# Routed-token row staging deepened from two buffers to three, with one scatter semaphore per buffer

A Trainium2 kernel in raw Bass, reviewed for correctness before it was run.

## The reference

~~~python
import numpy as np
import jax
import jax.numpy as jnp
def _softmax(x, axis=-1):
    return jax.nn.softmax(x, axis=axis)
def _gelu(x):
    return jax.nn.gelu(x, approximate=True)
def _silu(x):
    return jax.nn.silu(x)
def _sigmoid(x):
    return jax.nn.sigmoid(x)
def _layernorm(x, axis=-1, eps=1e-05):
    m = jnp.mean(x, axis=axis, keepdims=True)
    v = jnp.var(x, axis=axis, keepdims=True)
    return (x - m) / jnp.sqrt(v + eps)
def _scatter_add(tgt, idx, src, axis=0):
    return tgt.at[idx].add(src)
def _segment_sum(src, seg, n):
    return jax.ops.segment_sum(src, seg, n)
kernel_name = 'mk_xattn_ffn_d1_seqx_r8_934b3d'
def setup_inputs(seed: int=0):
    np.random.seed(seed)
    _w = jnp.asarray
    def _rec_inputs():
        import jax
        import jax.numpy as jnp
        _rk = jax.random.key(seed)
        x = -0.0002928 + 1 * jax.random.normal(jax.random.fold_in(_rk, 1), (64, 64, 128), jnp.float32)
        _lenS = 64 - jax.random.randint(jax.random.fold_in(_rk, 7), (64,), 0, max(1, 64 // 4) + 1, jnp.int32)
        _lenS2 = 64 - jax.random.randint(jax.random.fold_in(_rk, 8), (64,), 0, max(1, 64 // 4) + 1, jnp.int32)
        _ctx_1024P = jax.random.normal(jax.random.fold_in(_rk, 11), (64, 16, 128), jnp.float32)
        _ctx_1024c = jax.random.dirichlet(jax.random.fold_in(_rk, 511), 0.3 * jnp.ones((16,), jnp.float32), (64, 64))
        _ctx_1024t = jnp.einsum('bsk,bkd->bsd', _ctx_1024c, _ctx_1024P)
        _ctx_1024t = _ctx_1024t * jax.lax.rsqrt(jnp.mean(jnp.square(_ctx_1024t)) + 1e-12) * 0.953939
        ctx_1024 = -1.39393e-06 + 0.999914 * (_ctx_1024t + 0.3 * jax.random.normal(jax.random.fold_in(_rk, 611), (64, 64, 128), jnp.float32))
        return (x, ctx_1024)
    x, ctx_1024 = _rec_inputs()
    def _L0_xattn_setup():
        import jax, jax.numpy as jnp
        import numpy as np
        import math
        D_MODEL = 128
        N_HEADS = 16
        HEAD_DIM = D_MODEL // N_HEADS
        WINDOW = 64
        B, S = (2, 256)
        def _window_mask(seq_len: int, w: int) -> jnp.ndarray:
            idx = jnp.arange(seq_len)
            return jnp.abs(idx[:, None] - idx[None, :]) <= w
        key = jax.random.key(seed)
        ks = jax.random.split(key, 11)
        s = 1.0 / math.sqrt(D_MODEL)
        return {'query': jax.random.normal(ks[0], (B, S, D_MODEL), jnp.float32), 'key': jax.random.normal(ks[1], (B, S, D_MODEL), jnp.float32), 'value': jax.random.normal(ks[2], (B, S, D_MODEL), jnp.float32), 'Wq': jax.random.normal(ks[3], (D_MODEL, D_MODEL), jnp.float32) * s, 'bq': jnp.zeros((D_MODEL,), jnp.float32), 'Wk': jax.random.normal(ks[4], (D_MODEL, D_MODEL), jnp.float32) * s, 'bk': jnp.zeros((D_MODEL,), jnp.float32), 'Wv': jax.random.normal(ks[5], (D_MODEL, D_MODEL), jnp.float32) * s, 'bv': jnp.zeros((D_MODEL,), jnp.float32), 'Wo': jax.random.normal(ks[6], (D_MODEL, D_MODEL), jnp.float32) * s, 'bo': jnp.zeros((D_MODEL,), jnp.float32)}
    _L0_xattn_all = _L0_xattn_setup()
    _L0_xattn_in = {k: v for k, v in _L0_xattn_all.items() if k in ('Wq', 'bq', 'Wk', 'bk', 'Wv', 'bv', 'Wo', 'bo')}
    del _L0_xattn_all
    def _L0_ffn_setup():
        import jax, jax.numpy as jnp
        import numpy as np
        D_MODEL = 128
        EXPERT_DIM = 256
        N_EXPERTS = 8
        LN_EPS = 1e-05
        def _bit_quant(W):
            scale = jnp.clip(jnp.mean(jnp.abs(W), axis=-1, keepdims=True), 1e-05, None)
            w_q = jnp.clip(jnp.round(W / scale), -1.0, 1.0) * scale
            return W + jax.lax.stop_gradient(w_q - W)
        key = jax.random.key(seed)
        ks = jax.random.split(key, 7)
        x = jax.random.normal(ks[0], (4, 256, D_MODEL), dtype=jnp.float32)
        shared_w1 = jax.random.normal(ks[1], (EXPERT_DIM, D_MODEL), dtype=jnp.float32) / np.sqrt(EXPERT_DIM)
        shared_w2 = jax.random.normal(ks[2], (D_MODEL, EXPERT_DIM), dtype=jnp.float32) / np.sqrt(D_MODEL)
        expert_w1 = jax.random.normal(ks[3], (N_EXPERTS, EXPERT_DIM, D_MODEL), dtype=jnp.float32) / np.sqrt(EXPERT_DIM)
        expert_w2 = jax.random.normal(ks[4], (N_EXPERTS, D_MODEL, EXPERT_DIM), dtype=jnp.float32) / np.sqrt(D_MODEL)
        router_w = 0.02 * jax.random.normal(ks[5], (N_EXPERTS, D_MODEL), dtype=jnp.float32)
        ln_gamma = jnp.ones((D_MODEL,), dtype=jnp.float32)
        ln_beta = jnp.zeros((D_MODEL,), dtype=jnp.float32)
        return {'x': x, 'shared_w1': shared_w1, 'shared_w2': shared_w2, 'expert_w1': expert_w1, 'expert_w2': expert_w2, 'router_w': router_w, 'ln_gamma': ln_gamma, 'ln_beta': ln_beta}
    _L0_ffn_all = _L0_ffn_setup()
    _L0_ffn_in = {k: v for k, v in _L0_ffn_all.items() if k in ('shared_w1', 'shared_w2', 'expert_w1', 'expert_w2', 'router_w', 'ln_gamma', 'ln_beta')}
    del _L0_ffn_all
    return {'x': x, 'ctx_1024': ctx_1024, 'L0_xattn_Wq': _L0_xattn_in['Wq'], 'L0_xattn_bq': _L0_xattn_in['bq'], 'L0_xattn_Wk': _L0_xattn_in['Wk'], 'L0_xattn_bk': _L0_xattn_in['bk'], 'L0_xattn_Wv': _L0_xattn_in['Wv'], 'L0_xattn_bv': _L0_xattn_in['bv'], 'L0_xattn_Wo': _L0_xattn_in['Wo'], 'L0_xattn_bo': _L0_xattn_in['bo'], 'L0_ffn_shared_w1': _L0_ffn_in['shared_w1'], 'L0_ffn_shared_w2': _L0_ffn_in['shared_w2'], 'L0_ffn_expert_w1': _L0_ffn_in['expert_w1'], 'L0_ffn_expert_w2': _L0_ffn_in['expert_w2'], 'L0_ffn_router_w': _L0_ffn_in['router_w'], 'L0_ffn_ln_gamma': _L0_ffn_in['ln_gamma'], 'L0_ffn_ln_beta': _L0_ffn_in['ln_beta']}
def reference(x, ctx_1024, L0_xattn_Wq, L0_xattn_bq, L0_xattn_Wk, L0_xattn_bk, L0_xattn_Wv, L0_xattn_bv, L0_xattn_Wo, L0_xattn_bo, L0_ffn_shared_w1, L0_ffn_shared_w2, L0_ffn_expert_w1, L0_ffn_expert_w2, L0_ffn_router_w, L0_ffn_ln_gamma, L0_ffn_ln_beta):
    import jax
    import jax.numpy as jnp
    def _L0_xattn_ref(query, key, value, Wq, bq, Wk, bk, Wv, bv, Wo, bo):
        import jax, jax.numpy as jnp
        import numpy as np
        import math
        D_MODEL = 128
        N_HEADS = 16
        HEAD_DIM = D_MODEL // N_HEADS
        WINDOW = 64
        B, S = (2, 256)
        def _window_mask(seq_len: int, w: int) -> jnp.ndarray:
            idx = jnp.arange(seq_len)
            return jnp.abs(idx[:, None] - idx[None, :]) <= w
        b, s, _ = query.shape
        Q = (query @ Wq.T + bq).reshape(b, s, N_HEADS, HEAD_DIM).transpose(0, 2, 1, 3)
        K = (key @ Wk.T + bk).reshape(b, s, N_HEADS, HEAD_DIM).transpose(0, 2, 1, 3)
        V = (value @ Wv.T + bv).reshape(b, s, N_HEADS, HEAD_DIM).transpose(0, 2, 1, 3)
        scale = 1.0 / math.sqrt(HEAD_DIM)
        scores = jnp.einsum('bhqd,bhkd->bhqk', Q, K) * scale
        mask = _window_mask(s, WINDOW)
        scores = jnp.where(mask[None, None], scores, jnp.float32(-jnp.inf))
        attn = jax.nn.softmax(scores, axis=-1)
        out = jnp.einsum('bhqk,bhkd->bhqd', attn, V)
        out = out.transpose(0, 2, 1, 3).reshape(b, s, D_MODEL)
        return out @ Wo.T + bo
    def _L0_ffn_ref(x, shared_w1, shared_w2, expert_w1, expert_w2, router_w, ln_gamma, ln_beta):
        import jax, jax.numpy as jnp
        import numpy as np
        D_MODEL = 128
        EXPERT_DIM = 256
        N_EXPERTS = 8
        LN_EPS = 1e-05
        def _bit_quant(W):
            scale = jnp.clip(jnp.mean(jnp.abs(W), axis=-1, keepdims=True), 1e-05, None)
            w_q = jnp.clip(jnp.round(W / scale), -1.0, 1.0) * scale
            return W + jax.lax.stop_gradient(w_q - W)
        mu = jnp.mean(x, axis=-1, keepdims=True)
        var = jnp.mean(jnp.square(x - mu), axis=-1, keepdims=True)
        h = (x - mu) / jnp.sqrt(var + LN_EPS) * ln_gamma + ln_beta
        sw1, sw2 = (_bit_quant(shared_w1), _bit_quant(shared_w2))
        shared_out = jax.nn.silu(jnp.einsum('btd,fd->btf', h, sw1)) @ sw2.T
        probs = jax.nn.softmax(h @ router_w.T, axis=-1)
        top_prob = jnp.max(probs, axis=-1)
        top_idx = jnp.argmax(probs, axis=-1)
        ew1, ew2 = (_bit_quant(expert_w1), _bit_quant(expert_w2))
        h1 = jax.nn.silu(jnp.einsum('btd,efd->ebtf', h, ew1))
        eo = jnp.einsum('ebtf,edf->ebtd', h1, ew2)
        gate = jax.nn.one_hot(top_idx, N_EXPERTS, dtype=h.dtype) * top_prob[..., None]
        routed_out = jnp.einsum('ebtd,bte->btd', eo, gate)
        return shared_out + routed_out
    x = x + _L0_xattn_ref(_layernorm(x, axis=-1), ctx_1024, ctx_1024, L0_xattn_Wq, L0_xattn_bq, L0_xattn_Wk, L0_xattn_bk, L0_xattn_Wv, L0_xattn_bv, L0_xattn_Wo, L0_xattn_bo)
    x = x + _L0_ffn_ref(_layernorm(x, axis=-1), L0_ffn_shared_w1, L0_ffn_shared_w2, L0_ffn_expert_w1, L0_ffn_expert_w2, L0_ffn_router_w, L0_ffn_ln_gamma, L0_ffn_ln_beta)
    return x
_drawn_inputs = setup_inputs
def setup_inputs(seed=0):
    import zlib
    import numpy as np
    out = dict(_drawn_inputs(seed))
    spreads = {'L0_xattn_bq': (0.0, 0.341),
     'L0_xattn_bk': (0.0, 0.8),
     'L0_xattn_bv': (0.0, 0.1),
     'L0_xattn_bo': (0.0, 0.1),
     'L0_ffn_ln_gamma': (1.0, 0.2),
     'L0_ffn_ln_beta': (0.0, 0.336)}
    factors = {}
    for name, (base, spread) in spreads.items():
        noise = np.random.default_rng([zlib.crc32(name.encode()), seed]).standard_normal(out[name].shape)
        drawn = base * np.exp(spread * noise) if base else spread * noise
        out[name] = jnp.asarray(drawn.astype(out[name].dtype))
    for name, factor in factors.items():
        out[name] = (out[name] * factor).astype(out[name].dtype)
    return out
~~~

## The kernel before

This version passed the check below.

Parts that the change does not touch are left out, as marked.

~~~python
from contextlib import ExitStack
import concourse.bass as bass
from concourse import mybir
ALU = mybir.AluOpType
ACT = mybir.ActivationFunctionType
X = mybir.AxisListType.X
F32 = mybir.dt.float32
F16 = mybir.dt.float16
BF16 = mybir.dt.bfloat16
I32 = mybir.dt.int32
P = 128
D = 128
S = 64
HEADS, HD = 16, 8
QUADS = HEADS // 4
TILE = 128
CH = 256
NB = CH // S
EXPERTS = 8
FE = 256
BLOCKS = EXPERTS + 1
LN_EPS = 1e-5
VW = HD + 1
LNE = 4.1588830833596715
ROW = 2 * D + 4
GATE, TOKEN = 2 * D, 2 * D + 1
def block_program(nc, x_in, ctx_in, wts_in, ffn_in, out):
    TOKENS = out.shape[0]
    NCH = TOKENS // CH
    NT = TOKENS // TILE
    LATER_SLOTS = NT - 1
    SLOTS = EXPERTS + LATER_SLOTS
    STEPS = -(-SLOTS // 2)
    FIXED = EXPERTS // 2
    ROWBUFS = 6
    NOWHERE = float(2 * TOKENS)
    SCALE = float(HD) ** -0.5
    SLOTS3 = 3
    qk_dram = nc.dram_tensor("qk_terms", (SLOTS3, 2, 4, P, CH), F16).ap()
    by_expert = nc.dram_tensor("rows_by_expert", (EXPERTS * TOKENS, ROW), F32).ap()
    with ExitStack() as stack:
        def sb(name, shape, dt=F32):
            return stack.enter_context(nc.sbuf_tensor(name, shape, dt))
        def sem(name):
            return stack.enter_context(nc.semaphore(name))
        ident = sb("ident", [P, P])
        identb = sb("identb", [P, P], BF16)
        wts = sb("wts", [P, WTS])
        wT = wts[:, 0:3 * P].rearrange("p (i c) -> p i c", i=3)
        woT = wts[:, 3 * P:4 * P]
        bo_row = wts[:, 4 * P:5 * P]
        rwT = wts[:, 5 * P:5 * P + EXPERTS]
        b_col = wts[:, 5 * P + 8:5 * P + 10]
        bv_col = wts[:, 5 * P + 10:5 * P + 11]
        ln_col = wts[:, 5 * P + 11:5 * P + 13]
        b_row = sb("b_row", [P, D])
        w_in = sb("w_in", [P, BLOCKS, 2, FE])
# ... lines 58 to 66 left out
        t2 = sb("t2", [P, BLOCKS, 2, D])
        zeros = sb("zeros", [P, ROW])
        lne = sb("lne", [P, 1])
        warm = sb("warm", [P, 1])
        x_all = sb("x_all", [P, NCH, 2, D])
        c_t = sb("c_t", [P, NCH, CH])
        x_res = sb("x_res", [P, 2, 2, D])
        stats = sb("stats", [P, 2, 6])
        mv = sb("mv", [P, 2, 2, 2])
# ... lines 76 to 79 left out
        minus_half = sb("minus_half", [P, 2])
        xn = sb("xn", [P, 2, 2, D])
        xT = sb("xT", [P, 2, CH])
        qk_hl = sb("qk_hl", [P, 2, 2, 2, CH], F16)
        q_t = sb("q_t", [P, SLOTS3, QUADS, CH], F16)
        k_t = sb("k_t", [P, SLOTS3, QUADS, NB, 4, S], F16)
        v_t = sb("v_t", [P, 2, NB, 2 * QUADS, 2, VW])
        negmax = sb("negmax", [P, 2, P], BF16)
        negmaxT = sb("negmaxT", [P, 2, P], BF16)
        sel = sb("sel", [P, HEADS // 2, 2, S], BF16)
        e_t = sb("e_t", [P, 2, 2, 4, 2, S])
        rden = sb("rden", [P, HEADS])
        attn = sb("attn", [P, 2, 2, HEADS, HD])
        attnT = sb("attnT", [P, CH])
        stats2 = sb("stats2", [P, 2, 6])
        mv2 = sb("mv2", [P, 2, 2])
        w2var = sb("w2var", [P, 2])
        rstd2 = sb("rstd2", [P, 2])
        rows = sb("rows", [P, 2, 2, ROW])
        hT32 = sb("hT32", [P, CH])
        top = sb("top", [P, 2])
        shifted = sb("shifted", [P, 2, EXPERTS])
        is_top = sb("is_top", [P, 2, EXPERTS])
        first = sb("first", [P, 2])
        onehot_b = sb("onehot_b", [P, 2, EXPERTS], BF16)
        expo = sb("expo", [P, 2, EXPERTS])
        expsum = sb("expsum", [P, 2])
        seen = sb("seen", [P, EXPERTS], BF16)
        seen2 = sb("seen2", [P, EXPERTS], BF16)
        pos8m = sb("pos8m", [P, 2, EXPERTS])
        dest = sb("dest", [P, 2, 2], I32)
        before = sb("before", [P, P], BF16)
        ones_b = sb("ones_b", [P, P], BF16)
        rank8 = sb("rank8", [P, EXPERTS])
        region8 = sb("region8", [P, EXPERTS])
        thr = sb("thr", [P, EXPERTS, NT - 1])
        tri8 = sb("tri8", [P, EXPERTS, EXPERTS])
# ... lines 117 to 140 left out
        tab = sb("tab", [1, 2, LATER_SLOTS], I32)
        in_rows = sb("in_rows", [P, ROWBUFS, 2, ROW])
        h32 = sb("h32", [P, 2, CH])
        h_hi = sb("h_hi", [P, 2, CH], F16)
# ... lines 145 to 148 left out
        o_idx_f = sb("o_idx_f", [P, 2])
        o_idx = sb("o_idx", [P, 2, 2], I32)
        banks = [stack.enter_context(nc.psum_tensor(f"bank{i}", [P, 512], F32)) for i in range(8)]
        A = banks[0:2]
        ST = banks[2:4]
        AV = banks[4]
        M0, M1, M2 = banks[5:8]
        XT = (banks[0], banks[7])
        F1 = ((banks[1], banks[2]), (banks[3], banks[4]))
        YY = (banks[5], banks[6])
        wts_loaded = sem("wts_loaded")
        ffn_w_loaded = [sem(f"ffn_w_loaded{i}") for i in range(BLOCKS)]
        x_loaded = [sem(f"x_loaded{i}") for i in range(7)]
        c_loaded = [sem(f"c_loaded{i}") for i in range(7)]
        q_stored = [sem(f"q_stored{i}") for i in range(SLOTS3)]
        k_stored = [sem(f"k_stored{i}") for i in range(SLOTS3)]
        terms_loaded = [sem(f"terms_loaded{i}") for i in range(SLOTS3)]
        region_cleared = sem("region_cleared")
        scattered = [sem("scattered0"), sem("scattered1")]
        rows_loaded = [sem("rows_loaded0"), sem("rows_loaded1")]
        rows_free = sem("rows_free")
        out_stored = [sem("out_stored0"), sem("out_stored1")]
        consts = sem("consts")
        ident_ready = sem("ident_ready")
        zeros_ready = sem("zeros_ready")
        k_zeroed = sem("k_zeroed")
        vconsts = sem("vconsts")
        bv_proj = sem("bv_proj")
        bo_ready = sem("bo_ready")
        w_abs_done = sem("w_abs_done")
        w_rows_done = sem("w_rows_done")
        w2_scaled = sem("w2_scaled")
        w_turned = sem("w_turned")
        weights_done = sem("weights_done")
        stats_done = sem("stats_done")
        rstd_done = sem("rstd_done")
        xn_ready = sem("xn_ready")
# ... lines 186 to 215 left out
        dest_done = sem("dest_done")
        row_done = sem("row_done")
        seen_done = sem("seen_done")
        carried = sem("carried")
        chain = sem("chain")
        st_chain = sem("st_chain")
        st2_chain = sem("st2_chain")
        pick_chain = sem("pick_chain")
        gate_chain = sem("gate_chain")
# ... lines 225 to 242 left out
        LATE = NCH + 2
        LATER = {2 * e - 1: e for e in range(1, BLOCKS)}
        def chunks(eng, body):
            for c in range(LATE):
                body(c, c % 2, c)
        def twos(c, r, shift):
            return (c + (shift + 2 - (r + shift) % 2)) * 8
        def uses(c):
# ... lines 251 to 253 left out
        def v_sums(hp):
            return M1[64 * hp:64 * hp + 64, 0:CH].rearrange("p (x d) -> p x d", d=HD)
        def v_part(r, hp, lo=0, hi=HD):
            return v_t[64 * hp:64 * hp + 64, r].rearrange("p b pr hp d -> p hp (b pr) d")[:, hp, :, lo:hi]
        def attn_bank(c):
            return M1 if c < NCH - 1 else ST[0]
        def y_bank(c):
            return M0 if c < NCH - 1 else ST[1]
        def has(j):
            return 0 <= j < NCH
        GROUPS = ((0, 1), (1, 4), (4, 8), (8, 10), (10, 12), (12, 14), (14, NCH))
        def group_of(k):
# ... lines 266 to 268 left out
        def landed(u):
            return sum(16 * len(tiles(w)) for w in range(u % 2, u + 1, 2))
        def steps(body):
            for u in range(STEPS):
# ... lines 273 to 275 left out
        def _(sp):
# ... lines 277 to 327 left out
            def clear_regions():
                for e in range(EXPERTS):
                    sp.dma_start(by_expert[e * TOKENS:e * TOKENS + TILE], zeros[:, :]).then_inc(region_cleared, 16)
            def body(c, r, k):
                if has(k + 3):
                    store_terms(c + 3, 0)
                    store_terms(c + 3, 1)
                if has(k + 2):
                    if k == 0:
                        sp.wait_ge(k_zeroed, 3)
                    load_terms(c + 2)
                if k == 0:
                    clear_regions()
                if k in (1, 3, 5, 7):
                    load_x(3 + k // 2)
                    load_c(3 + k // 2)
                if k % 2 == 0 and k < 2 * BLOCKS - 4:
                    load_ffn_weights(2 + k // 2)
            chunks(sp, body)
            sp.wait_ge(scattered[0], NCH * 16)
            sp.wait_ge(scattered[1], NCH * 16)
            def body(u, m, r):
                if u >= 2:
                    sp.wait_ge(h_turned, u - 1)
                    carry_waits(sp)
                sp.wait_ge(rows_free, u + 1)
                carry_waits(sp)
                if u == FIXED:
                    sp.wait_ge(tab_done, 1)
                for i in tiles(u):
                    if u < FIXED:
                        row = (2 * u + i) * TOKENS
                        rows_of = by_expert[row:row + TILE]
                    else:
                        k = 2 * (u - FIXED) + i
                        row = sp.value_load(tab[0:1, 0, k:k + 1], min_val=0, max_val=EXPERTS * TOKENS - TILE)
                        rows_of = by_expert[bass.ds(row, TILE), :]
                    sp.dma_start(in_rows[:, m, i, :], rows_of).then_inc(rows_loaded[r], 16)
            steps(body)
            for u in (STEPS - 2, STEPS - 1):
                sp.wait_ge(out_stored[u % 2], landed(u))
        @block.gpsimd
        def _(pool):
            n = [0]
# ... lines 372 to 375 left out
            words = lambda a: a.bitcast(F32)
            nc.gpsimd.memset(minus_half[:, :], -0.5)
            then(nc.gpsimd.memset(ident[:, :], 0.0))
            nc.gpsimd.affine_select(out=ident[:, :], in_=ident[:, :], compare_op=ALU.not_equal, fill=1.0,
                                    base=0, pattern=[[-1, P]], channel_multiplier=1).then_inc(ident_ready, 1)
            nc.gpsimd.memset(ones_b[:, :], 1.0)
            nc.gpsimd.memset(words(k_t[:, 0].rearrange("p q b m s -> p (q b m s)")), 0.0).then_inc(k_zeroed, 1)
            def x_scale(c, r, k):
                pool.wait_ge(stats_done, c + 1)
                if k >= 2:
                    pool.wait_ge(xn_ready, c - 1)
                nc.gpsimd.tensor_tensor(rstd[:, r], veps[:, r], minus_half[:, :], ALU.pow).then_inc(rstd_done, 1)
                pool.wait_ge(rstd_done, c * 2 + 1)
                nc.gpsimd.tensor_tensor(nmr[:, r], negmean[:, r], rstd[:, r], ALU.mult).then_inc(rstd_done, 1)
            x_scale(0, 0, 0)
            pool.wait_ge(ident_ready, 1)
            nc.gpsimd.tensor_copy(identb[:, :], ident[:, :])
            nc.gpsimd.memset(before[:, :], 1.0)
            then(nc.gpsimd.memset(words(sel[:].rearrange("p a b s -> p (a b s)")), 0.0))
            x_scale(1, 1, 1)
            pool.wait_ge(xn_ready, 2)
            nc.gpsimd.affine_select(out=sel[:], in_=sel[:], compare_op=ALU.not_equal, fill=1.0, base=0,
                                    pattern=[[-2, HEADS // 2], [-1, 2], [0, S]], channel_multiplier=1)
            nc.gpsimd.affine_select(out=before[:, :], in_=before[:, :], compare_op=ALU.is_gt, fill=0.0,
                                    base=0, pattern=[[1, P]], channel_multiplier=-1)
            x_scale(2, 0, 2)
            pool.wait_ge(xn_ready, 3)
            nc.gpsimd.memset(words(k_t[:, 1].rearrange("p q b m s -> p (q b m s)")), 0.0).then_inc(k_zeroed, 1)
            then(nc.gpsimd.memset(tri8[:], 1.0))
            nc.gpsimd.affine_select(out=tri8[:], in_=tri8[:], compare_op=ALU.is_ge, fill=0.0, base=0,
                                    pattern=[[1, EXPERTS], [-1, EXPERTS]], channel_multiplier=0)
            iotas = ((rank8[:, :], [[-1, EXPERTS]], EXPERTS, 0), (region8[:, :], [[TOKENS, EXPERTS]], 0, 0),
                     (seen[:, :], [[TOKENS // P, EXPERTS]], 0, 0),
                     (thr[:], [[0, EXPERTS], [TILE, NT - 1]], TILE, 0), (slot_no[:, :], [[1, LATER_SLOTS]], 0, 0),
                     (part_no[:, :], [[0, 1]], 0, 1))
            for o, pat, base, cm in iotas:
                last = nc.gpsimd.iota(o, pattern=pat, base=base, channel_multiplier=cm, allow_small_or_imprecise_dtypes=True)
            last.then_inc(consts, 1)
            x_scale(3, 1, 3)
            nc.gpsimd.memset(words(k_t[:, 2].rearrange("p q b m s -> p (q b m s)")), 0.0).then_inc(k_zeroed, 1)
            pool.wait_ge(bo_ready, 1)
            def scale2(c, k):
                pool.wait_ge(st2_chain, c * 4 + 4)
                nc.gpsimd.tensor_scalar(w2var[:, :], mv2[:, :, 1], 1.0 + LN_EPS, LN_EPS * LN_EPS, ALU.mult, ALU.add).then_inc(stats2_done, 1)
                pool.wait_ge(stats2_done, c + 1)
                if k >= 1:
                    pool.wait_ge(n2_done, c * 2)
                nc.gpsimd.tensor_tensor(rstd2[:, :], w2var[:, :], minus_half[:, :], ALU.pow).then_inc(rstd2_done, 1)
            def normalise2(c, r):
                pool.wait_ge(rstd2_done, c + 1)
                for i in range(2):
                    nc.gpsimd.tensor_scalar(rows[:, r, i, 0:D], rows[:, r, i, D:2 * D], mv2[:, i, 0:1], rstd2[:, i:i + 1],
                                            ALU.subtract, ALU.mult).then_inc(n2_done, 1)
            def add_seen(c, k):
                pool.wait_ge(onehot_done, c + 1)
                if k >= 1:
                    pool.wait_ge(seen_done, c)
                nc.gpsimd.tensor_tensor(seen2[:, :], seen[:, :], onehot_b[:, 0, :], ALU.add).then_inc(seen_chain, 1)
                pool.wait_ge(seen_chain, c + 1)
                pool.wait_ge(pos_done, c + 1)
                nc.gpsimd.tensor_tensor(seen[:, :], seen2[:, :], onehot_b[:, 1, :], ALU.add).then_inc(seen_done, 1)
            def number_tokens(c, r, k):
                if k == 0:
                    pool.wait_ge(vconsts, 2)
                if k >= 2:
                    pool.wait_ge(scattered[r], twos(c, r, -2) * 2)
                nc.gpsimd.iota(rows[:, r, :, TOKEN], pattern=[[TILE, 2]], base=c * CH, channel_multiplier=1,
                               allow_small_or_imprecise_dtypes=True).then_inc(token_done, 1)
            def scatter(c, r, k):
                pool.wait_ge(dest_done, c + 1)
                if k == 0:
                    pool.wait_ge(region_cleared, EXPERTS * 16)
                pool.wait_ge(row_done, c + 1)
                pool.wait_ge(n2_done, (c + 1) * 2)
                pool.wait_ge(token_done, c + 1)
                carry_waits(pool)
                for i in range(2):
                    nc.gpsimd.indirect_dma_start(by_expert, bass.IndirectOffsetOnAxis(ap=dest[:, r, i:i + 1], axis=0),
                                                 rows[:, r, i, :], None).then_inc(scattered[r], 16)
            def body(c, r, k):
                if has(k + 4):
                    x_scale(c + 4, r, k + 4)
                if has(k - 2) and k < NCH + 1:
                    add_seen(c - 2, k - 2)
                if has(k - 1):
                    if k >= 3:
                        pool.wait_ge(x2_done, c - 2)
                    nc.gpsimd.tensor_tensor(x_res[:, 1 - r], x_all[:, c - 1], b_row[:, :].unsqueeze(1).to_broadcast([P, 2, D]),
                                            ALU.add).then_inc(res_ready, 1)
                if has(k - 1):
                    scale2(c - 1, k - 1)
                    normalise2(c - 1, 1 - r)
                if has(k - 2):
                    number_tokens(c - 2, r, k - 2)
                    scatter(c - 2, r, k - 2)
            chunks(pool, body)
            def store_rows(u, m, r):
# ... lines 473 to 475 left out
                for i in tiles(u):
                    nc.gpsimd.indirect_dma_start(out, bass.IndirectOffsetOnAxis(ap=o_idx[:, r, i:i + 1], axis=0),
                                                 o_rows[:, r, i, :], None, bounds_check=TOKENS - 1,
                                                 oob_is_err=False).then_inc(out_stored[r], 16)
            pool.sem_inc(rows_free, ROWBUFS)
            steps(store_rows)
        @block.tensor
        def _(pe):
            mm, tr = nc.tensor.matmul, nc.tensor.transpose
            def turn_x(c, r, k):
                pe.wait_ge(xn_ready, c + 1)
                if k >= 5:
                    pe.wait_ge(x2_done, c - 4)
                for i in range(2):
                    last = tr(M0[:, i * P:(i + 1) * P], xn[:, r, i, :], ident[:, :])
                last.then_inc(x_turned, 1)
            def proj_q(c, r):
                pe.wait_ge(xT_ready, c + 1)
                mm(M0[:, 0:CH], wT[:, 0, :], xT[:, r, :], start=True, stop=True).then_inc(q_proj, 1)
            def proj_k(c, k, before_it):
                pe.wait_ge(c_loaded[group_of(k)], 16)
                before_it()
                mm(M1[:, 0:CH], wT[:, 1, :], c_t[:, c], start=True, stop=True).then_inc(k_proj, 1)
            def proj_v(c, before_it):
                before_it()
                for b in range(NB):
                    src = c_t[:, c, b * S:(b + 1) * S]
                    for hp in range(2):
                        last = mm(M1[64 * hp:64 * hp + 64, b * 64:(b + 1) * 64], src, wT[:, 2, 64 * hp:64 * hp + 64], start=True, stop=True,
                                  skip_group_check=True)
                last.then_inc(v_proj, 1)
            def scores_a(T, i, hh):
# ... lines 508 to 511 left out
                for b in range(2):
                    for q in (2 * hh, 2 * hh + 1):
                        t0 = i * TILE + b * S
                        last = mm(A[hh][b * S:(b + 1) * S, (q % 2) * 256:(q % 2 + 1) * 256],
                                  q_t[:, s, q, t0:t0 + S], k_t[:, s, q, 2 * i + b].rearrange("p m s -> p (m s)"), start=True, stop=True,
                                  skip_group_check=True)
                last.then_inc(a_done[hh], 1)
            def turn_negmax(T, i, before_it):
                before_it()
                for hh in range(2):
                    pe.wait_ge(max_done[hh], T + 1)
                tr(M2[:, :].bitcast(BF16)[:, 0:P], negmax[:, i, :], identb[:, :]).then_inc(negmax_turned, 1)
            def scores_st(T, i, hh):
                s = T // 2 % SLOTS3
# ... lines 526 to 528 left out
                for pr in range(4):
# ... lines 530 to 533 left out
                    for b in range(2):
                        t0 = i * TILE + b * S
                        last = mm(ST[hh][:, pr * 128 + b * S:pr * 128 + (b + 1) * S],
                                  k_t[:, s, q, 2 * i + b, m:m + 2, :].rearrange("p m s -> p (m s)"), q_t[:, s, q, t0:t0 + S],
# ... lines 538 to 549 left out
                last.then_inc(av_done, 1)
            def turn_attn(c, r, before_it):
                pe.wait_ge(attn_done, (c + 1) * 2)
                before_it()
                carry_waits(pe)
                for i in range(2):
                    last = tr(attn_bank(c)[:, i * P:(i + 1) * P], attn[:, r, i].rearrange("p a b -> p (a b)"), ident[:, :])
                last.then_inc(attn_turned, 1)
            def proj_o(c, before_it):
                pe.wait_ge(attnT_ready, c + 1)
                before_it()
                for i in range(2):
                    last = mm(y_bank(c)[:, i * P:(i + 1) * P], attnT[:, i * P:(i + 1) * P], woT[:, :], start=True, stop=True)
                last.then_inc(y_done, 1)
            def turn_n2(c, r, before_it):
                pe.wait_ge(n2_done, (c + 1) * 2)
                before_it()
                for i in range(2):
                    last = tr(M1[:, i * P:(i + 1) * P], rows[:, r, i, 0:D], ident[:, :])
                last.then_inc(n2_turned, 1)
            def route(c, before_it):
                pe.wait_ge(hT_ready, c + 1)
                before_it()
                for i in range(2):
                    last = mm(M2[:, i * EXPERTS:(i + 1) * EXPERTS], hT32[:, i * TILE:(i + 1) * TILE], rwT[:, :],
                              start=True, stop=True)
                last.then_inc(logits_done, 1)
            def count(c, k, before_it):
                pe.wait_ge(onehot_done, c + 1)
                if k >= 3:
                    pe.wait_ge(seen_done, c)
                before_it()
                mm(M2[:, 0:EXPERTS], before[:, :], onehot_b[:, 0, :], start=True, stop=False)
                mm(M2[:, 0:EXPERTS], ones_b[:, :], seen[:, :], start=False, stop=True)
                mm(M2[:, EXPERTS:2 * EXPERTS], before[:, :], onehot_b[:, 1, :], start=True, stop=False)
                mm(M2[:, EXPERTS:2 * EXPERTS], ones_b[:, :], onehot_b[:, 0, :], start=False, stop=False)
                mm(M2[:, EXPERTS:2 * EXPERTS], ones_b[:, :], seen[:, :], start=False, stop=True).then_inc(pos_done, 1)
            nothing = lambda: None
            def turn_weights(e, bank):
                j = e % 2
                pe.wait_ge(w_rows_done, e + 1)
                pe.wait_ge(w2_scaled, e + 1)
                for n in range(2):
                    tr(bank[:, FE:FE + FE // 2].bitcast(BF16)[:, n * P:(n + 1) * P], w1_rows[:, j, n * P:(n + 1) * P], identb[:, :])
                for n in range(2):
                    last = tr(bank[:, n * D:(n + 1) * D], w2_rows[:, j, n * P:(n + 1) * P], ident[:, :])
                last.then_inc(w_turned, 1)
            def warm_up(times):
# ... lines 598 to 624 left out
            def body(c, r, k):
                if k == NCH:
                    if k - 1 in LATER:
                        pe.wait_ge(weights_done, LATER[k - 1] + 1)
# ... lines 629 to 636 left out
                    return
                if k == NCH + 1:
                    turn_n2(c - 2, r, lambda: pe.wait_ge(hT_ready, c - 2))
                    route(c - 2, lambda: pe.wait_ge(dest_done, c - 2))
# ... lines 641 to 760 left out
        def _(act):
# ... lines 762 to 798 left out
            def k_hi(c, r, k):
# ... lines 800 to 802 left out
                if k >= 2:
                    act.wait_ge(k_stored[(c - 2) % SLOTS3], uses(c - 2) * 2)
                fn(qk_hl[:, r, 1, 0, :], M1[:, 0:CH], ACT.Identity, bias=b_col[:, 1:2]).then_inc(k_hi_done, 1)
            def keep_v(c, r, k):
                act.wait_ge(v_proj, c + 1)
# ... lines 808 to 825 left out
            def keep_hT(c):
                act.wait_ge(n2_turned, c + 1)
                fn(hT32[:, :], M1[:, 0:CH], ACT.Identity, bias=ln_col[:, 1:2], scale=ln_col[:, 0:1]).then_inc(hT_ready, 1)
            lne_col = lne[:, 0:1]
            act.wait_ge(zeros_ready, 1)
# ... lines 831 to 849 left out
            def body(c, r, k):
# ... lines 851 to 858 left out
                if has(k):
                    exponentials(c * 2, 0, 2 * k, 1)
                if k == NCH:
                    keep_attnT(c - 1)
                if has(k - 2):
# ... lines 864 to 871 left out
                if has(k):
                    keep_negmaxT(c * 2 + 1, 1, k)
                if has(k - 1) and k < NCH:
                    keep_attnT(c - 1)
                if has(k + 4):
# ... lines 877 to 888 left out
            def keep_h(u, r):
                w = len(tiles(u)) * TILE
                act.wait_ge(h_turned, u + 1)
                if u >= 2:
# ... lines 893 to 902 left out
            def silus(u, r, experts):
                w = len(tiles(u)) * TILE
                act.wait_ge(f1_done, u * 2 + 1)
                if u >= 2:
# ... lines 907 to 911 left out
                for i, e in enumerate(experts):
                    for c in range(2):
                        last = fn(g32[:, r, 1, c, i * TILE:(i + 1) * TILE], F1[r][1][:, c * CH + i * TILE:c * CH + (i + 1) * TILE],
                                  ACT.Silu, scale=scale_of(e, c))
                last.then_inc(g32_done, 1)
# ... lines 917 to 925 left out
        def _(dve):
# ... lines 927 to 934 left out
            v.memset(lne[:, :], LNE)
            v.memset(rows[:, :, :, 2 * D:ROW], 0.0)
            v.memset(negmax[:], 0.0)
            then(v.memset(v_t[:], 0.0))
# ... lines 939 to 942 left out
            def x_moments(c, r, k):
                dve.wait_ge(x_loaded[group_of(k)], 16)
                for i in range(2):
                    v.bn_stats(stats[:, i, :], x_all[:, c, i, :]).then_inc(st_chain, 1)
            def x_aggregate(c, r, k):
                if k >= 2:
# ... lines 949 to 953 left out
            def x_eps(c, r):
                dve.wait_ge(st_chain, c * 4 + 4)
                v.tensor_scalar(negmean[:, r], mv[:, r, :, 0], -1.0, None, ALU.mult)
                v.tensor_scalar(veps[:, r], mv[:, r, :, 1], LN_EPS, None, ALU.add).then_inc(stats_done, 1)
            def x_stats(c, r, k):
                x_moments(c, r, k)
# ... lines 960 to 965 left out
            def k_lo(c, r):
                dve.wait_ge(k_hi_done, c + 1)
                v.scalar_tensor_tensor(qk_hl[:, r, 1, 1, :], M1[:, 0:CH], b_col[:, 1:2], qk_hl[:, r, 1, 0, :],
                                       ALU.add, ALU.subtract).then_inc(k_lo_done, 1)
            def maxima(T, i, k, hh):
                dve.wait_ge(a_done[hh], T + 1)
                if k >= 1:
                    dve.wait_ge(negmax_turned, T - 1)
                v.tensor_reduce(negmax[:, i, 8 * hh:8 * hh + 8], A[hh][:, :].rearrange("p (a b) -> p a b", b=S),
                                X, ALU.max, negate=True).then_inc(max_done[hh], 1)
            av = AV[:, 0:HEADS * VW].rearrange("p (h d) -> p h d", d=VW)
            def denominators(T):
                dve.wait_ge(av_done, T + 1)
                v.reciprocal(rden[:, :], av[:, :, HD]).then_inc(rden_done, 1)
            def divide(T, r, i):
                dve.wait_ge(rden_done, T + 1)
                v.tensor_tensor(attn[:, r, i], av[:, :, 0:HD], rden[:, :].unsqueeze(2).to_broadcast([P, HEADS, HD]),
                                ALU.mult).then_inc(attn_done, 1)
            def residual(c, r, k):
                dve.wait_ge(y_done, c + 1)
                dve.wait_ge(res_ready, c + 1)
                if k >= 2:
                    dve.wait_ge(scattered[r], twos(c, r, -2) * 2)
                v.tensor_tensor(rows[:, r, :, D:2 * D], y_bank(c)[:, 0:CH].rearrange("p (a b) -> p a b", a=2), x_res[:, r],
                                ALU.add).then_inc(x2_done, 1)
            def moments2(c, r):
                dve.wait_ge(x2_done, c + 1)
                for i in range(2):
                    v.bn_stats(stats2[:, i, :], rows[:, r, i, D:2 * D]).then_inc(st2_chain, 1)
            def aggregate2(c, k):
                if k >= 1:
                    dve.wait_ge(n2_done, c * 2)
                for i in range(2):
                    dve.wait_ge(st2_chain, c * 4 + 1 + i)
                    carry_waits(dve)
                    v.bn_aggr(mv2[:, i, :], stats2[:, i, :]).then_inc(st2_chain, 1)
            lg = M2[:, 0:2 * EXPERTS].rearrange("p (a b) -> p a b", a=2)
            wide = lambda a: a.unsqueeze(2).to_broadcast([P, 2, EXPERTS])
            def pick_top(c):
                dve.wait_ge(logits_done, c + 1)
                v.tensor_reduce(top[:, :], lg, X, ALU.max).then_inc(pick_chain, 1)
            def pick_shift(c, k):
                dve.wait_ge(pick_chain, c * 3 + 1)
                if k >= 1:
                    dve.wait_ge(expo_done, c)
                v.tensor_tensor(shifted[:], lg, wide(top[:, :]), ALU.subtract).then_inc(shifted_done, 1)
            def pick_rank(c):
                dve.wait_ge(shifted_done, c + 1)
                v.scalar_tensor_tensor(is_top[:], shifted[:], 0.0, rank8[:, :].unsqueeze(1).to_broadcast([P, 2, EXPERTS]),
                                       ALU.is_equal, ALU.mult).then_inc(pick_chain, 1)
            def pick_first(c):
                dve.wait_ge(pick_chain, c * 3 + 2)
                v.tensor_reduce(first[:, :], is_top[:], X, ALU.max).then_inc(pick_chain, 1)
            def pick_onehot(c, k):
                dve.wait_ge(pick_chain, c * 3 + 3)
                if k >= 1:
                    dve.wait_ge(seen_done, c)
                v.tensor_tensor(onehot_b[:], is_top[:], wide(first[:, :]), ALU.is_equal).then_inc(onehot_done, 1)
            def gate_sum(c):
                dve.wait_ge(expo_done, c + 1)
                v.tensor_reduce(expsum[:, :], expo[:], X, ALU.add).then_inc(gate_chain, 1)
            def gate(c, r):
                dve.wait_ge(gate_chain, c + 1)
                v.reciprocal(rows[:, r, :, GATE], expsum[:, :]).then_inc(row_done, 1)
            def place_pick(c):
                dve.wait_ge(pos_done, c + 1)
                v.tensor_tensor(pos8m[:], M2[:, 0:2 * EXPERTS].rearrange("p (a b) -> p a b", a=2), onehot_b[:],
                                ALU.mult).then_inc(place_chain, 1)
            def place_rows(c, r):
                dve.wait_ge(place_chain, c + 1)
                with nc.allow_low_precision(reason="whole numbers below 2 ** 24"):
                    v.tensor_reduce(dest[:, r, :], pos8m[:], X, ALU.add).then_inc(dest_done, 1)
            def quantise(e):
                j = e % 2
                dve.wait_ge(w_abs_done, e + 1)
                if e >= 2:
                    dve.wait_ge(w_turned, e - 1)
                v.tensor_scalar(s1[:, 2 * e:2 * e + 2], w_sum[:, j, 0:2], 0.5 / D, 1e-5, ALU.mult, ALU.max)
                v.tensor_scalar(s2[:, j:j + 1], w_sum[:, j, 2:3], 0.5 / FE, 1e-5, ALU.mult, ALU.max).then_inc(chain, 1)
                n[0] += 1
                dve.wait_ge(chain, n[0])
                for c in range(2):
# ... lines 1048 to 1078 left out
            def body(c, r, k):
                if k == NCH:
                    denominators(c * 2 - 1)
                    dve.wait_ge(attn_turned, c - 2)
# ... lines 1083 to 1095 left out
                    return
                if k == NCH + 1:
                    pick_top(c - 2)
                    pick_shift(c - 2, k - 2)
# ... lines 1100 to 1158 left out
            dve.wait_ge(cnt_read, 1)
            v.tensor_scalar(valid[:, 0:EXPERTS], cnt[:, :], part_no[:, 0:1], None, ALU.is_gt)
            then(v.tensor_tensor(over[:], cnt[:, :].unsqueeze(2).to_broadcast([P, EXPERTS, NT - 1]), thr[:], ALU.is_gt))
            then(v.tensor_reduce(tiles8[:, :], over[:], X, ALU.add))
            then(v.tensor_tensor(prod8[:], tiles8[:, :].unsqueeze(1).to_broadcast([P, EXPERTS, EXPERTS]), tri8[:], ALU.mult))
            v.tensor_tensor(next8[:, 0:EXPERTS - 1], cnt[:, 1:EXPERTS], cnt[:, 0:EXPERTS - 1], ALU.subtract)
            v.tensor_scalar(next8[:, EXPERTS - 1:EXPERTS], cnt[:, EXPERTS - 1:EXPERTS], -1.0, None, ALU.mult)
            then(v.tensor_reduce(upto8[:, :], prod8[:], X, ALU.add))
            then(v.tensor_tensor(sl_ge[:], col8(slot_no[:, :]), row8(upto8[:, :]), ALU.is_ge))
# ... lines 1168 to 1171 left out
            then(v.tensor_reduce(sl_n0[:, :], sl_m2[:], X, ALU.add))
            then(v.tensor_scalar(sl_n[:, :], sl_n0[:, :], cnt[:, 0:1], None, ALU.add))
            v.tensor_scalar(sl_last[:, :], sl_n[:, :], -float(TILE), 0.0, ALU.add, ALU.max)
            then(v.tensor_tensor(sl_j[:, :], slot_no[:, :], sl_start[:, :], ALU.subtract))
            then(v.tensor_scalar(sl_j[:, :], sl_j[:, :], float(TILE), float(TILE), ALU.mult, ALU.add))
# ... lines 1177 to 1193 left out
            def finish_rows(u, m, r):
# ... lines 1195 to 1210 left out
                dve.wait_ge(o_chain, u + 1)
                v.tensor_scalar(o_idx[:, r, 0:w], o_idx_f[:, 0:w], NOWHERE, None, ALU.add).then_inc(parts_done, 1)
            def body(u, m, r):
                if u + 1 < STEPS:
# ... lines 1215 to 1221 left out
WTS = 5 * P + 13
def kernel(**inputs):
# ... lines 1224 to 1244 left out
    args = [nc.dram_tensor(name, value.shape, mybir.dt.from_np(value.dtype), kind="ExternalInput").ap() for name, value in arrays.items()]
    args.append(nc.dram_tensor("out", (shape[0] * shape[1], shape[2]), F32, kind="ExternalOutput").ap())
# ... lines 1247 to 1250 left out
~~~

## The change

The `rows` tile stages, for each chunk of 256 tokens, the normalised row, the residual row, the gate and the token number before an indirect DMA scatters them into `by_expert`. The change gives it three slots, indexed by `c % ROWS3`, in place of two, with one `scattered` semaphore per slot. The residual add and the token numbering of a chunk then wait for the scatter three chunks back rather than two, so a slow scatter no longer holds up the Vector engine.

~~~diff
--- before.py
+++ after.py
@@ -35,8 +35,9 @@
     ROWBUFS = 6
     NOWHERE = float(2 * TOKENS)
     SCALE = float(HD) ** -0.5
     SLOTS3 = 3
+    ROWS3 = 3
     qk_dram = nc.dram_tensor("qk_terms", (SLOTS3, 2, 4, P, CH), F16).ap()
     by_expert = nc.dram_tensor("rows_by_expert", (EXPERTS * TOKENS, ROW), F32).ap()
     with ExitStack() as stack:
         def sb(name, shape, dt=F32):
@@ -94,9 +95,9 @@
         stats2 = sb("stats2", [P, 2, 6])
         mv2 = sb("mv2", [P, 2, 2])
         w2var = sb("w2var", [P, 2])
         rstd2 = sb("rstd2", [P, 2])
-        rows = sb("rows", [P, 2, 2, ROW])
+        rows = sb("rows", [P, ROWS3, 2, ROW])
         hT32 = sb("hT32", [P, CH])
         top = sb("top", [P, 2])
         shifted = sb("shifted", [P, 2, EXPERTS])
         is_top = sb("is_top", [P, 2, EXPERTS])
@@ -163,9 +164,9 @@
         q_stored = [sem(f"q_stored{i}") for i in range(SLOTS3)]
         k_stored = [sem(f"k_stored{i}") for i in range(SLOTS3)]
         terms_loaded = [sem(f"terms_loaded{i}") for i in range(SLOTS3)]
         region_cleared = sem("region_cleared")
-        scattered = [sem("scattered0"), sem("scattered1")]
+        scattered = [sem(f"scattered{i}") for i in range(ROWS3)]
         rows_loaded = [sem("rows_loaded0"), sem("rows_loaded1")]
         rows_free = sem("rows_free")
         out_stored = [sem("out_stored0"), sem("out_stored1")]
         consts = sem("consts")
@@ -343,10 +344,10 @@
                     load_c(3 + k // 2)
                 if k % 2 == 0 and k < 2 * BLOCKS - 4:
                     load_ffn_weights(2 + k // 2)
             chunks(sp, body)
-            sp.wait_ge(scattered[0], NCH * 16)
-            sp.wait_ge(scattered[1], NCH * 16)
+            for i in range(ROWS3):
+                sp.wait_ge(scattered[i], len(range(i, NCH, ROWS3)) * 32)
             def body(u, m, r):
                 if u >= 2:
                     sp.wait_ge(h_turned, u - 1)
                     carry_waits(sp)
@@ -423,9 +424,9 @@
                 nc.gpsimd.tensor_tensor(rstd2[:, :], w2var[:, :], minus_half[:, :], ALU.pow).then_inc(rstd2_done, 1)
             def normalise2(c, r):
                 pool.wait_ge(rstd2_done, c + 1)
                 for i in range(2):
-                    nc.gpsimd.tensor_scalar(rows[:, r, i, 0:D], rows[:, r, i, D:2 * D], mv2[:, i, 0:1], rstd2[:, i:i + 1],
+                    nc.gpsimd.tensor_scalar(rows[:, c % ROWS3, i, 0:D], rows[:, c % ROWS3, i, D:2 * D], mv2[:, i, 0:1], rstd2[:, i:i + 1],
                                             ALU.subtract, ALU.mult).then_inc(n2_done, 1)
             def add_seen(c, k):
                 pool.wait_ge(onehot_done, c + 1)
                 if k >= 1:
@@ -436,11 +437,11 @@
                 nc.gpsimd.tensor_tensor(seen[:, :], seen2[:, :], onehot_b[:, 1, :], ALU.add).then_inc(seen_done, 1)
             def number_tokens(c, r, k):
                 if k == 0:
                     pool.wait_ge(vconsts, 2)
-                if k >= 2:
-                    pool.wait_ge(scattered[r], twos(c, r, -2) * 2)
-                nc.gpsimd.iota(rows[:, r, :, TOKEN], pattern=[[TILE, 2]], base=c * CH, channel_multiplier=1,
+                if k >= ROWS3:
+                    pool.wait_ge(scattered[c % ROWS3], c // ROWS3 * 32)
+                nc.gpsimd.iota(rows[:, c % ROWS3, :, TOKEN], pattern=[[TILE, 2]], base=c * CH, channel_multiplier=1,
                                allow_small_or_imprecise_dtypes=True).then_inc(token_done, 1)
             def scatter(c, r, k):
                 pool.wait_ge(dest_done, c + 1)
                 if k == 0:
@@ -450,9 +451,9 @@
                 pool.wait_ge(token_done, c + 1)
                 carry_waits(pool)
                 for i in range(2):
                     nc.gpsimd.indirect_dma_start(by_expert, bass.IndirectOffsetOnAxis(ap=dest[:, r, i:i + 1], axis=0),
-                                                 rows[:, r, i, :], None).then_inc(scattered[r], 16)
+                                                 rows[:, c % ROWS3, i, :], None).then_inc(scattered[c % ROWS3], 16)
             def body(c, r, k):
                 if has(k + 4):
                     x_scale(c + 4, r, k + 4)
                 if has(k - 2) and k < NCH + 1:
@@ -564,9 +565,9 @@
             def turn_n2(c, r, before_it):
                 pe.wait_ge(n2_done, (c + 1) * 2)
                 before_it()
                 for i in range(2):
-                    last = tr(M1[:, i * P:(i + 1) * P], rows[:, r, i, 0:D], ident[:, :])
+                    last = tr(M1[:, i * P:(i + 1) * P], rows[:, c % ROWS3, i, 0:D], ident[:, :])
                 last.then_inc(n2_turned, 1)
             def route(c, before_it):
                 pe.wait_ge(hT_ready, c + 1)
                 before_it()
@@ -983,16 +984,16 @@
                                 ALU.mult).then_inc(attn_done, 1)
             def residual(c, r, k):
                 dve.wait_ge(y_done, c + 1)
                 dve.wait_ge(res_ready, c + 1)
-                if k >= 2:
-                    dve.wait_ge(scattered[r], twos(c, r, -2) * 2)
-                v.tensor_tensor(rows[:, r, :, D:2 * D], y_bank(c)[:, 0:CH].rearrange("p (a b) -> p a b", a=2), x_res[:, r],
+                if k >= ROWS3:
+                    dve.wait_ge(scattered[c % ROWS3], c // ROWS3 * 32)
+                v.tensor_tensor(rows[:, c % ROWS3, :, D:2 * D], y_bank(c)[:, 0:CH].rearrange("p (a b) -> p a b", a=2), x_res[:, r],
                                 ALU.add).then_inc(x2_done, 1)
             def moments2(c, r):
                 dve.wait_ge(x2_done, c + 1)
                 for i in range(2):
-                    v.bn_stats(stats2[:, i, :], rows[:, r, i, D:2 * D]).then_inc(st2_chain, 1)
+                    v.bn_stats(stats2[:, i, :], rows[:, c % ROWS3, i, D:2 * D]).then_inc(st2_chain, 1)
             def aggregate2(c, k):
                 if k >= 1:
                     dve.wait_ge(n2_done, c * 2)
                 for i in range(2):
@@ -1025,9 +1026,9 @@
                 dve.wait_ge(expo_done, c + 1)
                 v.tensor_reduce(expsum[:, :], expo[:], X, ALU.add).then_inc(gate_chain, 1)
             def gate(c, r):
                 dve.wait_ge(gate_chain, c + 1)
-                v.reciprocal(rows[:, r, :, GATE], expsum[:, :]).then_inc(row_done, 1)
+                v.reciprocal(rows[:, c % ROWS3, :, GATE], expsum[:, :]).then_inc(row_done, 1)
             def place_pick(c):
                 dve.wait_ge(pos_done, c + 1)
                 v.tensor_tensor(pos8m[:], M2[:, 0:2 * EXPERTS].rearrange("p (a b) -> p a b", a=2), onehot_b[:],
                                 ALU.mult).then_inc(place_chain, 1)
~~~

## The check

The check is the build for the chip, then a run in the instruction-level simulator with its race detector on. The run must end, and the outputs must be finite and agree with the reference within bounds. The ways it can end:

A. it passes
B. a data race: two accesses to the same memory (SBUF, PSUM or DRAM) that nothing orders, a PSUM bank conflict among them
C. a semaphore race: a wait that different increments can meet, or an increment or clear that is not ordered with a wait and can change what the wait sees
D. deadlock or hang: instructions wait on each other for ever, whether the build finds the cycle, the simulator stops, or the run times out
E. NaN or inf turns up in an output or on the way
F. wrong values: finite, but they differ from the reference by more than the check allows
G. a read of memory that was never written or still holds another tile's data, or an access out of bounds
H. the build refuses the kernel: no space, an operand or instruction that the hardware rules do not allow, or a check of the builder such as low-precision accumulation
I. the chip stops the program with an error

## The review, before the run

Sizes: TOKENS = 4096, so NCH = 16. `chunks` passes k = c over trips 0 to 17.

**Semaphore counts, safe.** Each chunk issues two scatters of 16 on `scattered[c % 3]`.
- Slot c % 3 has been used c // 3 times before chunk c, so `c // ROWS3 * 32` is the exact total through chunk c-3.
- SP's final waits are 192, 160 and 160 for 6, 5 and 5 chunks, which is right.
- Chunk c's increments cannot meet an earlier wait. `scatter(c)` follows `number_tokens(c)` on Pool, and through `row_done` it follows `residual(c)`. Both wait for chunk c-3.

**`rows` slots, safe.**
- `residual(c)` waits for scatter c-3.
- `normalise2(c)` inherits that wait through `x2_done`, `st2_chain` and `rstd2_done`.
- `gate(c)` comes after `residual(c)` on DVE.
- PE's read in `turn_n2(c-3)` precedes `dest_done` of c-3, so it precedes that scatter.
- Every visible index of `rows` was moved to `c % ROWS3`.
- The memset `rows[:, :, :, 2 * D:ROW]` covers the third slot, and columns 0 to 2D are written before the scatter.

**Other two-slot or single buffers, safe.** `x_res` is guarded by `x2_done`, `mv2` and `rstd2` by `n2_done`, and `onehot_b` by `seen_done`. None of these relied on `scattered`.

**Space.** The third slot adds 2080 bytes per partition. The visible tiles with a modest guess for the hidden ones stay below about 208 KiB. One more semaphore is no concern.

**Deadlock.** The new waits are weaker than the old ones, so no new cycle appears.

**`dest`, the place that deserves least trust.** It is still `sb("dest", [P, 2, 2], I32)` and still indexed by r = c % 2.
- DVE writes it in `place_rows(c, r)`: `v.tensor_reduce(dest[:, r, :], ...)`.
- The scatter reads it as its offsets: `IndirectOffsetOnAxis(ap=dest[:, r, i:i + 1], axis=0)`.
- `place_rows` waits only for `place_chain`, which comes from `pos_done`.
- The old `residual(c)` waited for scatter c-2, and that wait also protected slot r of `dest`. The new one waits only for scatter c-3, while `dest` still turns over every two chunks.

In the steady trips `place_rows(c)` runs in trip c+2, the trip that also holds `residual(c+1)`. That residual waits for scatter c-2. If it comes first in DVE's order, `dest` is covered by luck; that part of the body is not shown.

The tail has no such cover:
- `place_rows(15)` in trip 17 overwrites `dest[:, 1]`, last used by scatter 13.
- There is no `residual(16)`. The newest wait on DVE is `residual(15)`, on `scattered[0] >= 160`, which is chunk 12.
- Pool's `number_tokens(14)` and `number_tokens(15)` wait for chunks 11 and 12.
- No wait on `scattered[1] >= 160`, which would prove chunk 13 finished, precedes the write. SP's final wait is on another engine and feeds nothing back.

One indirect path exists. Scatter 13 is issued on Pool before `add_seen(14)`, whose `seen_done` reaches `count(15)`, then `pos_done`, then `place_rows(15)`. That proves the scatter was issued, not that it completed. The Trainium skill's "DMA: Bandwidth & Descriptors" makes the full completion count the ordering a kernel author has for a DMA. A detector that attributes the offset read to the DMA will report a write to `dest` unordered with it. If the offset read counts as in-order Pool work, the path suffices and the kernel passes.

**Numerics.** These are unchanged. Wrong rows could arise only if the `dest` overlap really occurred.

The repair would be three slots for `dest`, indexed by `c % ROWS3`, or a wait on scatter c-2 in `place_rows`.

Chances: A 0.32, B 0.59, C 0.02, D 0.01, E 0.01, F 0.02, G 0.01, H 0.02, I 0.00.

Forecast: B

## The result

The version failed with a data race.

~~~text
RaceCondition: Single-core race (core 0)
WRITE(dest) without proper synchronization with prior op READ(dest) that updates scattered0 to 16, but this WRITE only waited on scattered0 >= 0.
Prior Instruction I-1018 :  PL DMACopy out=[dt.float32@rows_by_expert_set:[[260, 32768], [1, 260]]] in=[dt.float32@rows_set:[[1560, 128], [1, 260]], dt.int32@dest_set:[[4, 128], [1, 1]], R[Pool_last_index_1016]] queue=qPoolDynamic mode=Copy oob_is_err=True cce_op=AluOpType.bypass single_packet=False ant_dge_precooked=False  update:S[scattered0]+=16
Current Instruction I-8089 : DVE TensorReduce wait:S[place_chain]>=3 out=[dt.int32@dest_set:[[4, 128], [1, 2]]] in=[dt.float32@pos8m_set:[[16, 128], [8, 2], [1, 8]]] op=AluOpType.add axis=AxisListType.X  update:S[dest_done]++1
~~~

## The repair

A later version passed the same check. Against the failing version:

~~~diff
--- before.py
+++ after.py
@@ -102,19 +102,19 @@
         shifted = sb("shifted", [P, 2, EXPERTS])
         is_top = sb("is_top", [P, 2, EXPERTS])
         first = sb("first", [P, 2])
         onehot_b = sb("onehot_b", [P, 2, EXPERTS], BF16)
         expo = sb("expo", [P, 2, EXPERTS])
         expsum = sb("expsum", [P, 2])
         seen = sb("seen", [P, EXPERTS], BF16)
         seen2 = sb("seen2", [P, EXPERTS], BF16)
         pos8m = sb("pos8m", [P, 2, EXPERTS])
-        dest = sb("dest", [P, 2, 2], I32)
+        dest = sb("dest", [P, ROWS3, 2], I32)
         before = sb("before", [P, P], BF16)
         ones_b = sb("ones_b", [P, P], BF16)
         rank8 = sb("rank8", [P, EXPERTS])
         region8 = sb("region8", [P, EXPERTS])
         thr = sb("thr", [P, EXPERTS, NT - 1])
         tri8 = sb("tri8", [P, EXPERTS, EXPERTS])
         slot_no = sb("slot_no", [P, LATER_SLOTS])
         part_no = sb("part_no", [P, 1])
         cnt = sb("cnt", [P, EXPERTS])
@@ -445,19 +445,19 @@
             def scatter(c, r, k):
                 pool.wait_ge(dest_done, c + 1)
                 if k == 0:
                     pool.wait_ge(region_cleared, EXPERTS * 16)
                 pool.wait_ge(row_done, c + 1)
                 pool.wait_ge(n2_done, (c + 1) * 2)
                 pool.wait_ge(token_done, c + 1)
                 carry_waits(pool)
                 for i in range(2):
-                    nc.gpsimd.indirect_dma_start(by_expert, bass.IndirectOffsetOnAxis(ap=dest[:, r, i:i + 1], axis=0),
+                    nc.gpsimd.indirect_dma_start(by_expert, bass.IndirectOffsetOnAxis(ap=dest[:, c % ROWS3, i:i + 1], axis=0),
                                                  rows[:, c % ROWS3, i, :], None).then_inc(scattered[c % ROWS3], 16)
             def body(c, r, k):
                 if has(k + 4):
                     x_scale(c + 4, r, k + 4)
                 if has(k - 2) and k < NCH + 1:
                     add_seen(c - 2, k - 2)
                 if has(k - 1):
                     if k >= 3:
                         pool.wait_ge(x2_done, c - 2)
@@ -1029,19 +1029,19 @@
                 dve.wait_ge(gate_chain, c + 1)
                 v.reciprocal(rows[:, c % ROWS3, :, GATE], expsum[:, :]).then_inc(row_done, 1)
             def place_pick(c):
                 dve.wait_ge(pos_done, c + 1)
                 v.tensor_tensor(pos8m[:], M2[:, 0:2 * EXPERTS].rearrange("p (a b) -> p a b", a=2), onehot_b[:],
                                 ALU.mult).then_inc(place_chain, 1)
             def place_rows(c, r):
                 dve.wait_ge(place_chain, c + 1)
                 with nc.allow_low_precision(reason="whole numbers below 2 ** 24"):
-                    v.tensor_reduce(dest[:, r, :], pos8m[:], X, ALU.add).then_inc(dest_done, 1)
+                    v.tensor_reduce(dest[:, c % ROWS3, :], pos8m[:], X, ALU.add).then_inc(dest_done, 1)
             def quantise(e):
                 j = e % 2
                 dve.wait_ge(w_abs_done, e + 1)
                 if e >= 2:
                     dve.wait_ge(w_turned, e - 1)
                 v.tensor_scalar(s1[:, 2 * e:2 * e + 2], w_sum[:, j, 0:2], 0.5 / D, 1e-5, ALU.mult, ALU.max)
                 v.tensor_scalar(s2[:, j:j + 1], w_sum[:, j, 2:3], 0.5 / FE, 1e-5, ALU.mult, ALU.max).then_inc(chain, 1)
                 n[0] += 1
                 dve.wait_ge(chain, n[0])
~~~

## Which parts matter

Each of these was run through the same check:

- only the part of the repair at lines 111 to 111 (from `dest = sb("dest", [P, 2, 2], I32)`) of the failing version: failed with a data race, as before
- only the part of the repair at lines 454 to 454 (from `nc.gpsimd.indirect_dma_start(by_expert, bass.IndirectOffsetOnAxis(ap=d`) of the failing version: was refused by the build ("IndexError: index 2 for dimension 1 is out of range [0, 2) for [128, 2, 2]. Note bass does not support negative indexing. /   line 472, in _: chunks(pool, body) /   line 248, in chunks: body(c, c % 2, c)")
- only the part of the repair at lines 1038 to 1038 (from `v.tensor_reduce(dest[:, r, :], pos8m[:], X, ALU.add).then_inc(dest_don`) of the failing version: was refused by the build ("IndexError: index 2 for dimension 1 is out of range [0, 2) for [128, 2, 2]. Note bass does not support negative indexing. /   line 1155, in _: chunks(dve, body) /   line 248, in chunks: body(c, c % 2, c)")
- the repair without its part at lines 111 to 111 (from `dest = sb("dest", [P, 2, 2], I32)`) of the failing version: was refused by the build ("IndexError: index 2 for dimension 1 is out of range [0, 2) for [128, 2, 2]. Note bass does not support negative indexing. /   line 472, in _: chunks(pool, body) /   line 248, in chunks: body(c, c % 2, c)")
- the repair without its part at lines 454 to 454 (from `nc.gpsimd.indirect_dma_start(by_expert, bass.IndirectOffsetOnAxis(ap=d`) of the failing version: failed with a data race, as before
- the repair without its part at lines 1038 to 1038 (from `v.tensor_reduce(dest[:, r, :], pos8m[:], X, ALU.add).then_inc(dest_don`) of the failing version: failed with a data race, as before

## Why

The change gives `rows` three slots but leaves `dest`, the offsets of the same scatter, with two. `dest` stays `sb("dest", [P, 2, 2], I32)` and is still indexed by `r = c % 2` in two places:
- the write, `v.tensor_reduce(dest[:, r, :], pos8m[:], X, ALU.add).then_inc(dest_done, 1)`;
- the read, `bass.IndirectOffsetOnAxis(ap=dest[:, r, i:i + 1], axis=0)`.

`place_rows` has no wait on `scattered` of its own. Its only wait is `dve.wait_ge(place_chain, c + 1)`.

Before the change, `residual(c)` supplied the missing order on the same engine. For c = 2 its wait was `scattered[0] >= twos(2, 0, -2) * 2`, which is 16 * 2 = 32, the two scatters of chunk 0. `place_rows(2)` needs the logits computed from the rows of `residual(2)`, so it came after that wait. A wait written for `rows` thus guarded `dest` as well.

After the change the condition is `if k >= ROWS3`, so `residual(2)` waits for no scatter. From chunk 3 on, the wait reaches back three chunks, while `dest` is reused after two.

The message fits chunks 0 and 2:
- `wait:S[place_chain]>=3` is `place_rows` with c + 1 = 3, so c = 2 and slot 0.
- The prior DMA updates `scattered0` to 16. That is the first increment on this semaphore, so it is chunk 0 with i = 0, which read slot 0.
- "only waited on scattered0 >= 0" says that DVE had carried no wait on that semaphore. The next wait that could have helped is `residual(3)` on `scattered[0] >= 32`. It cannot have stood ahead of this write in DVE's order.

There is an indirect order. `scatter(0)` is issued on Pool in trip 2, ahead of `add_seen(1)` in trip 3. `pick_onehot(2)` waits for `seen_done >= 2`, and `place_rows(2)` depends on it. This proves issue but not completion. The detector holds the offset read open until the DMA's own increment.

The repair gives `dest` `ROWS3` slots and indexes both the write and the read by `c % ROWS3`. Chunk c then reuses the slot of chunk c-3, for which `residual(c)` already waits. At c = 3 that is `scattered[0] >= 32`. At c = 15 it is `scattered[0] >= 160`, which covers chunks 0, 3, 6, 9 and 12. The write is now ordered after the DMA's full count, so this is a cure and not a silencing.

The runs of parts show that all three lines are needed:
- Three slots with the old indices race as before.
- Either index line alone, or both without the larger tile, is refused with an `IndexError`.
- The larger tile with only one of the two index lines also fails with a data race; there writer and reader also disagree on the slot, first at chunk 2.

A wait in `place_rows` on chunk c-2's own scatter semaphore should also restore the order (not run).

The evidence does not settle whether any offset was in fact overwritten before use, because the run stopped at the race.

## On a chip

Harm is possible but not shown: if the software descriptor generator still had offsets of chunk 0 to read when `place_rows(2)` wrote, those rows would land at chunk 2's destinations in `by_expert`. The Trainium skill's DMA page makes the full completion count the ordering that a kernel author has. Nothing shown says when an indirect DMA reads its offsets, and the issue order through `seen_done` may make the window narrow or empty.

## The review in hindsight

The review forecast B and named the right buffer. The deciding step was "that wait also protected slot r of `dest`. The new one waits only for scatter c-3, while `dest` still turns over every two chunks."

It also raised the question whether the detector counts the offset read as in-order Pool work or as part of the DMA. The message answers it: the read belongs to the DMA until its increment.

One gap is left. The review rested its firm case on the tail, `place_rows(15)` against scatter 13, and allowed that the steady trips might be "covered by luck". The race fired at the first reuse, `place_rows(2)` against chunk 0. The condition `if k >= ROWS3` shows that `residual(2)` has no scatter wait at all, so only `residual(3)` could have covered this write. Working chunk 2 with numbers would have named the earliest place at risk. The order of the two calls in DVE's body is left out above, so the review could not decide that part.

## What to carry to other kernels

When a buffer gets more slots and its reuse wait moves back by a trip, list every other buffer that the same consumer reads, such as the offset tile of an indirect DMA, and ask which wait protects each. A wait written for one tile may be the only order for another. Work the first reuse with numbers, since the new condition can skip there a wait that the old one made. Proof that a DMA was issued is not proof that it has finished with its operands; the full completion count is.
